# A change to a kernel

A Trainium2 kernel in Tile. Each change is traced through the code before it is run; then its result is given, and at the end why.

## The inputs

From the reference program:

~~~python
kernel_name = 'mk_conv_attn_hybrid_d2_conv_nchw384_d136e6'
~~~

The reference program's inputs, by name, type and shape:

~~~text
x: float32 [4, 384, 32, 32]
L0_conv_x_proj_weight: float32 [4, 44, 384]
L0_conv_dt_projs_weight: float32 [4, 384, 12]
L0_conv_dt_projs_bias: float32 [4, 384]
L0_conv_A_logs: float32 [1536, 16]
L0_conv_Ds: float32 [1536]
L0_conv_ln_weight: float32 [384]
L0_conv_ln_bias: float32 [384]
L1_attn_Wq: float32 [384, 384]
L1_attn_Wk: float32 [384, 384]
L1_attn_Wv: float32 [384, 384]
L1_ffn_gate_w: float32 [384, 4]
L1_ffn_gate_b: float32 [4]
L1_ffn_w1: float32 [4, 384, 1536]
L1_ffn_b1: float32 [4, 1536]
L1_ffn_w2: float32 [4, 1536, 384]
L1_ffn_b2: float32 [4, 384]
~~~

## The kernel

This version passes the check below.

~~~python
from contextlib import ExitStack
import concourse.bass as bass
import concourse.tile as tile
from concourse import mybir
from concourse.masks import make_identity
from concourse._compat import with_exitstack
F32 = mybir.dt.float32
AF = mybir.ActivationFunctionType
ALU = mybir.AluOpType
AX = mybir.AxisListType
PSUM = bass.MemoryType.PSUM
DRAM = bass.MemoryType.DRAM
P = 128
B = 4
C = 384
M = C // P
HW = 32
L = HW * HW
NH = L // 512
K = 4
N = 16
R = 12
E = 4
HID = 4 * C
NF = HID // P
BC0 = 32
XD = BC0 + 2 * N
NEG = -1.0e30
DJ = 32
NI = P // DJ
NQ = N // NI
NJ = P // DJ
NG = C // DJ
PAIRS = ((0, 2), (1, 3))
@with_exitstack
def hybrid_kernel(
    ctx: ExitStack,
    tc: tile.TileContext,
    x: bass.AP,
    w_x: bass.AP,
    w_dt: bass.AP,
    dt_bias: bass.AP,
    a_logs: bass.AP,
    d_skip: bass.AP,
    ln_w: bass.AP,
    ln_b: bass.AP,
    wq: bass.AP,
    wk: bass.AP,
    wv: bass.AP,
    gate_w: bass.AP,
    gate_b: bass.AP,
    w1: bass.AP,
    b1: bass.AP,
    w2: bass.AP,
    b2: bass.AP,
    group: bass.AP,
    out: bass.AP,
):
    nc = tc.nc
    const = ctx.enter_context(tc.tile_pool(name="const", bufs=1))
    dram = ctx.enter_context(tc.tile_pool(name="dram", bufs=1, space=DRAM))
    ident = const.tile([P, P], F32, tag="ident", name="ident")
    make_identity(nc, ident)
    mean_w = const.tile([P, P], F32, tag="mean_w", name="mean_w")
    nc.vector.memset(mean_w, 1.0 / C)
    eps = const.tile([P, 1], F32, tag="eps", name="eps")
    nc.vector.memset(eps, 1e-5)
    x1 = [dram.tile([P, M, L], F32, tag=f"x1_{b}", name=f"x1_{b}") for b in range(B)]
    def layernorm(psum, tmp, dst, src, name):
        mu = psum.tile([P, 512], F32, tag="pm", name=f"mu_{name}")
        for c in range(M):
            nc.tensor.matmul(mu, mean_w, src[:, c, :], start=(c == 0), stop=(c == M - 1))
        nc.vector.tensor_tensor(
            dst, src, mu.unsqueeze(1).to_broadcast([P, M, 512]), ALU.subtract
        )
        sq = tmp.tile([P, M, 512], F32, tag="ln_sq", name=f"sq_{name}")
        nc.scalar.activation(sq, dst, AF.Square)
        var = psum.tile([P, 512], F32, tag="pm", name=f"var_{name}")
        for c in range(M):
            nc.tensor.matmul(var, mean_w, sq[:, c, :], start=(c == 0), stop=(c == M - 1))
        rstd = tmp.tile([P, 512], F32, tag="ln_rstd", name=f"rstd_{name}")
        nc.scalar.activation(rstd, var, AF.Sqrt, bias=eps)
        nc.vector.reciprocal(rstd, rstd)
        nc.vector.tensor_tensor(
            dst, dst, rstd.unsqueeze(1).to_broadcast([P, M, 512]), ALU.mult
        )
    with ExitStack() as ph:
        wts = ph.enter_context(tc.tile_pool(name="s_w", bufs=1))
        one = ph.enter_context(tc.tile_pool(name="s_one", bufs=1))
        two = ph.enter_context(tc.tile_pool(name="s_two", bufs=2))
        bcp = ph.enter_context(tc.tile_pool(name="s_bc", bufs=3))
        dtp = ph.enter_context(tc.tile_pool(name="s_dt", bufs=6))
        hp = ph.enter_context(tc.tile_pool(name="s_h", bufs=4))
        scr = ph.enter_context(tc.tile_pool(name="s_scr", bufs=4, space=DRAM))
        ps_y = ph.enter_context(tc.tile_pool(name="s_psy", bufs=1, space=PSUM))
        ps_b = ph.enter_context(tc.tile_pool(name="s_psb", bufs=2, space=PSUM))
        ps_m = ph.enter_context(tc.tile_pool(name="s_psm", bufs=2, space=PSUM))
        def load_x(b):
            xn = one.tile([P, M, L], F32, tag="xn", name=f"xn_{b}")
            nc.sync.dma_start(xn, x[b].rearrange("(m p) l -> p m l", p=P))
            return xn
        first_x = load_x(0)
        grp = wts.tile([P, M, C], F32, tag="grp", name="grp")
        nc.scalar.dma_start(grp, group.rearrange("(c p) d -> p c d", p=P))
        wx = wts.tile([P, M, K, XD], F32, tag="wx", name="wx")
        nc.scalar.dma_start(wx, w_x.rearrange("(c p) k j -> p c k j", p=P))
        wdt = wts.tile([R, K, C], F32, tag="wdt", name="wdt")
        nc.scalar.dma_start(wdt, w_dt)
        dtb = wts.tile([P, K, M], F32, tag="dtb", name="dtb")
        nc.scalar.dma_start(dtb, dt_bias)
        lnw = wts.tile([P, M], F32, tag="lnw", name="lnw")
        nc.scalar.dma_start(lnw, ln_w)
        lnb = wts.tile([P, M], F32, tag="lnb", name="lnb")
        nc.scalar.dma_start(lnb, ln_b)
        dsk = wts.tile([P, M, K], F32, tag="dsk", name="dsk")
        nc.scalar.dma_start(dsk, d_skip)
        dsum = wts.tile([P, M], F32, tag="dsum", name="dsum")
        nc.vector.tensor_reduce(dsum, dsk, AX.X, ALU.add)
        a_raw = wts.tile([P, K * NG, N], F32, tag="a_raw", name="a_raw")
        for i in range(NI):
            nc.scalar.dma_start(
                a_raw[i * DJ : (i + 1) * DJ], a_logs.rearrange("(g d) n -> d g n", d=DJ)
            )
        a4 = wts.tile([P, K * NG, NQ], F32, tag="a4", name="a4")
        for i in range(NI):
            s = slice(i * DJ, (i + 1) * DJ)
            nc.vector.tensor_copy(
                a4[s], a_raw[s].rearrange("p g (q i) -> p g q i", i=NI)[:, :, :, i]
            )
        nc.scalar.activation(a4, a4, AF.Exp)
        nc.vector.tensor_scalar_mul(a4, a4, -1.0)
        sel = wts.tile([P, DJ], F32, tag="sel", name="sel")
        nc.vector.tensor_reduce(sel, ident.rearrange("p (i d) -> p d i", d=DJ), AX.X, ALU.add)
        def groupnorm(b, xn):
            st = two.tile([P, M, NH, 6], F32, tag="gn_st", name=f"gn_st_{b}")
            mv = two.tile([P, M, 2], F32, tag="gn_mv", name=f"gn_mv_{b}")
            for m in range(M):
                for h in range(NH):
                    nc.vector.bn_stats(st[:, m, h, :], xn[:, m, h * 512 : (h + 1) * 512])
                nc.vector.bn_aggr(mv[:, m, :], st[:, m].rearrange("p h s -> p (h s)"))
            def over_group(v, name):
                ps = ps_m.tile([P, 512], F32, tag="pm", name=f"gn_{name}_{b}")
                for m in range(M):
                    for c in range(M):
                        nc.tensor.matmul(
                            ps[:, m : m + 1],
                            grp[:, c, m * P : (m + 1) * P],
                            v[:, c : c + 1],
                            start=(c == 0),
                            stop=(c == M - 1),
                        )
                return ps[:, :M]
            mean_c = two.tile([P, M], F32, tag="gn_mc", name=f"gn_mc_{b}")
            nc.vector.tensor_copy(mean_c, mv[:, :, 0])
            mean = two.tile([P, M], F32, tag="gn_mean", name=f"gn_mean_{b}")
            nc.vector.tensor_copy(mean, over_group(mean_c, "mean"))
            dev = two.tile([P, M], F32, tag="gn_dev", name=f"gn_dev_{b}")
            nc.vector.tensor_sub(dev, mean_c, mean)
            nc.vector.tensor_mul(dev, dev, dev)
            nc.vector.tensor_add(dev, dev, mv[:, :, 1])
            rstd = two.tile([P, M], F32, tag="gn_rstd", name=f"gn_rstd_{b}")
            nc.scalar.activation(rstd, over_group(dev, "var"), AF.Sqrt, bias=eps)
            nc.vector.reciprocal(rstd, rstd)
            xt = one.tile([P, M, L], F32, tag="xt", name=f"xt_{b}")
            for m in range(M):
                nc.vector.tensor_scalar(
                    xn[:, m, :], xn[:, m, :], mean[:, m : m + 1], rstd[:, m : m + 1],
                    ALU.subtract, ALU.mult,
                )
                nc.scalar.copy(
                    xt[:, m, :].rearrange("p (w h) -> p w h", h=HW),
                    xn[:, m, :].rearrange("p (h w) -> p w h", w=HW),
                )
            return xt
        pend = {}
        def project_x(b, k):
            u = state[b][0] if k % 2 == 0 else state[b][1]
            xd = two.tile([XD, L], F32, tag=f"xd{k // 2}", name=f"xd_{b}_{k}")
            for h in range(NH):
                s = bass.ts(h, 512)
                ps = ps_m.tile([P, 512], F32, tag="pm", name=f"pxd_{b}_{k}_{h}")
                for c in range(M):
                    nc.tensor.matmul(
                        ps[:XD, :], wx[:, c, k, :], u[:, c, s], start=(c == 0), stop=(c == M - 1)
                    )
                nc.scalar.copy(xd[:, s], ps[:XD, :])
            rows = scr.tile([2, N, L], F32, tag="rows", name=f"rows_{b}_{k}")
            nc.sync.dma_start(rows.rearrange("j n l -> (j n) l"), xd[BC0:XD, :])
            dts = scr.tile([2, C, L], F32, tag="dts", name=f"dts_{b}_{k}")
            pend[b, k] = (u, xd, rows, dts)
        def project_dt(b, k, m):
            u, xd, rows, dts = pend[b, k]
            dt = two.tile([P, 2, L], F32, tag="dt", name=f"dt_{b}_{k}_{m}")
            for h in range(NH):
                s = bass.ts(h, 512)
                ps = ps_m.tile([P, 512], F32, tag="pm", name=f"pdt_{b}_{k}_{m}_{h}")
                nc.tensor.matmul(
                    ps, wdt[:, k, m * P : (m + 1) * P], xd[:R, s], start=True, stop=True
                )
                (nc.scalar.activation(dt[:, 0, s], ps, AF.Exp, bias=dtb[:, k, m : m + 1]), nc.scalar.activation(dt[:, 0, s], dt[:, 0, s], AF.Ln, bias=1.0))
            nc.vector.tensor_mul(dt[:, 1, :], dt[:, 0, :], u[:, m, :])
            nc.scalar.dma_start(
                dts[:, m * P : (m + 1) * P, :].rearrange("j p l -> p j l"), dt
            )
        def spread_dt(b, k, g):
            dts = pend[b, k][3]
            out_ = []
            for j, tag in enumerate(("dt4", "du4")):
                t = dtp.tile([P, L], F32, tag=tag, name=f"{tag}_{b}_{k}_{g}")
                src = dts[j, g * DJ : (g + 1) * DJ, :]
                src = bass.AP(tensor=src.tensor, offset=src.offset, ap=[[0, NI], *src.ap])
                nc.sync.dma_start(t, src)
                out_.append(t)
            return out_
        def spread_bc(b, k, m, q):
            rows = pend[b, k][2]
            bc = bcp.tile([P, 2, L], F32, tag="bc", name=f"bc_{b}_{k}_{m}_{q}")
            for j in range(2):
                src = rows[j, q * NI : (q + 1) * NI, :]
                src = bass.AP(
                    tensor=src.tensor, offset=src.offset, ap=[src.ap[0], [0, DJ], src.ap[1]]
                )
                nc.sync.dma_start(bc[:, j, :], src)
            return bc
        def unit(b, k, m, q, j, dt4, du4, bc, y, first, last):
            g = m * NJ + j
            step = -1 if k >= 2 else 1
            name = f"{b}_{k}_{g}_{q}"
            da = two.tile([P, L], F32, tag="da", name=f"da_{name}")
            nc.scalar.activation(da, dt4, AF.Exp, scale=a4[:, k * NG + g, q : q + 1])
            v = ps_b.tile([P, L], F32, tag="v", name=f"v_{name}")
            nc.vector.tensor_tensor(v, du4, bc[:, 0, :], ALU.mult)
            h = hp.tile([P, L], F32, tag="h", name=f"h_{name}")
            nc.vector.tensor_tensor_scan(
                h[:, ::step], da[:, ::step], v[:, ::step], 0.0, op0=ALU.mult, op1=ALU.add
            )
            nc.gpsimd.tensor_tensor(h, h, bc[:, 1, :], ALU.mult)
            for half in range(NH):
                s = bass.ts(half, 512)
                nc.tensor.matmul(
                    y[j * DJ : (j + 1) * DJ, s], sel, h[:, s], start=first, stop=last,
                    tile_position=(0, j * DJ),
                )
        state = {}
        def ready_image(b):
            xn = first_x if b == 0 else load_x(b)
            state[b] = (xn, groupnorm(b, xn))
        def finish(b, yb, xr):
            for h in range(NH):
                s = bass.ts(h, 512)
                layernorm(ps_m, one, yb[:, :, s], yb[:, :, s], f"l0_{b}_{h}")
            for m in range(M):
                nc.scalar.activation(
                    yb[:, m, :], yb[:, m, :], AF.Gelu,
                    bias=lnb[:, m : m + 1], scale=lnw[:, m : m + 1],
                )
                nc.vector.tensor_add(xr[:, m, :], xr[:, m, :], yb[:, m, :])
            nc.scalar.dma_start(x1[b], xr)
        def preparation(b, pair):
            todo = []
            if pair == 0:
                todo.append(lambda: ready_image(b))
            ks = PAIRS[pair]
            for k in ks:
                todo.append(lambda k=k: project_x(b, k))
            for m in range(M):
                for k in ks:
                    todo.append(lambda k=k, m=m: project_dt(b, k, m))
            return todo
        stages = [(b, pair) for b in range(B) for pair in range(2)]
        todo = []
        for f in preparation(*stages[0]):
            f()
        yb = {}
        xr = {}
        for si, (b, pair) in enumerate(stages):
            if si + 1 < len(stages):
                todo.extend(preparation(*stages[si + 1]))
            count = 0
            for m in range(M):
                y = ps_y.tile([P, L], F32, tag="y", name=f"y_{b}_{pair}_{m}")
                for k in PAIRS[pair]:
                    dt4 = [spread_dt(b, k, m * NJ + j) for j in range(NJ)]
                    for q in range(NQ):
                        bc = spread_bc(b, k, m, q)
                        for j in range(NJ):
                            unit(
                                b, k, m, q, j, *dt4[j], bc, y,
                                k == PAIRS[pair][0] and q == 0, k == PAIRS[pair][1] and q == NQ - 1,
                            )
                            count += 1
                            if count % 8 == 4 and todo:
                                todo.pop(0)()
                if pair == 0:
                    if m == 0:
                        yb[b] = one.tile([P, M, L], F32, tag="yb", name=f"yb_{b}")
                        xr[b] = one.tile([P, M, L], F32, tag="xr", name=f"xr_{b}")
                        nc.scalar.dma_start(xr[b], x[b].rearrange("(m p) l -> p m l", p=P))
                    nc.vector.scalar_tensor_tensor(
                        yb[b][:, m, :], state[b][0][:, m, :], dsum[:, m : m + 1], y,
                        ALU.mult, ALU.add,
                    )
                else:
                    v = yb[b][:, m, :].rearrange("p (h w) -> p h w", w=HW)
                    nc.vector.tensor_tensor(
                        v, v, y.rearrange("p (w h) -> p h w", h=HW), ALU.add
                    )
            if pair == 1:
                todo.insert(0, lambda b=b: finish(b, yb[b], xr[b]))
        for f in todo:
            f()
    keep = ctx.enter_context(tc.tile_pool(name="keep", bufs=1))
    t2 = keep.tile([P, M, B * L], F32, tag="t2", name="t2")
    with ExitStack() as ph:
        wts = ph.enter_context(tc.tile_pool(name="a_w", bufs=1))
        one = ph.enter_context(tc.tile_pool(name="a_one", bufs=1))
        two = ph.enter_context(tc.tile_pool(name="a_two", bufs=2))
        small = ph.enter_context(tc.tile_pool(name="a_small", bufs=4))
        ps_m = ph.enter_context(tc.tile_pool(name="a_psm", bufs=2, space=PSUM))
        ps_s = ph.enter_context(tc.tile_pool(name="a_pss", bufs=2, space=PSUM))
        ps_t = ph.enter_context(tc.tile_pool(name="a_pst", bufs=1, space=PSUM))
        ps_o = ph.enter_context(tc.tile_pool(name="a_pso", bufs=1, space=PSUM))
        wqkv = wts.tile([P, 3, M, C], F32, tag="wqkv", name="wqkv")
        for j, src in enumerate((wq, wk, wv)):
            nc.scalar.dma_start(wqkv[:, j], src.rearrange("(c p) d -> p c d", p=P))
        causal = wts.tile([P, P], F32, tag="causal", name="causal")
        nc.gpsimd.memset(causal, 0.0)
        nc.gpsimd.affine_select(
            out=causal, in_=causal, compare_op=ALU.is_ge, fill=NEG, base=0,
            pattern=[[-1, P]], channel_multiplier=1,
        )
        scale = float(C) ** -0.5
        def load_t(b):
            xb = two.tile([P, M, L], F32, tag="xb", name=f"xb_{b}")
            nc.sync.dma_start(xb, x1[b])
            return xb
        nxt = load_t(0)
        for b in range(B):
            xb = nxt
            if b + 1 < B:
                nxt = load_t(b + 1)
            xn = one.tile([P, M, L], F32, tag="axn", name=f"axn_{b}")
            for h in range(NH):
                s = bass.ts(h, 512)
                layernorm(ps_m, two, xn[:, :, s], xb[:, :, s], f"at_{b}_{h}")
            qt = one.tile([P, M, L], F32, tag="qt", name=f"qt_{b}")
            kt = one.tile([P, M, L], F32, tag="kt", name=f"kt_{b}")
            for j, dst in ((0, qt), (1, kt)):
                for m in range(M):
                    for h in range(NH):
                        s = bass.ts(h, 512)
                        ps = ps_m.tile([P, 512], F32, tag="pm", name=f"pqk_{b}_{j}_{m}_{h}")
                        for c in range(M):
                            nc.tensor.matmul(
                                ps, wqkv[:, j, c, m * P : (m + 1) * P], xn[:, c, s],
                                start=(c == 0), stop=(c == M - 1),
                            )
                        if j == 0:
                            nc.scalar.copy(dst[:, m, s], ps)
                        else:
                            nc.vector.tensor_copy(dst[:, m, s], ps)
            vt = one.tile([P, L // P, C], F32, tag="vt", name=f"vt_{b}")
            for i in range(L // P):
                ps = ps_m.tile([P, 512], F32, tag="pm", name=f"pv_{b}_{i}")
                for c in range(M):
                    nc.tensor.matmul(
                        ps[:, :C], xn[:, c, i * P : (i + 1) * P], wqkv[:, 2, c, :],
                        start=(c == 0), stop=(c == M - 1),
                    )
                nc.vector.tensor_copy(vt[:, i, :], ps[:, :C])
            for h in range(NH):
                pt = two.tile([P, L // P, 512], F32, tag="pt", name=f"pt_{b}_{h}")
                for q in range(4):
                    i = 4 * h + q
                    wd = (i + 1) * P
                    ss = ps_s.tile([P, L], F32, tag="ss", name=f"ss_{b}_{i}")
                    for o in range(0, wd, 512):
                        e = min(wd, o + 512)
                        for c in range(M):
                            nc.tensor.matmul(
                                ss[:, o:e], qt[:, c, i * P : (i + 1) * P], kt[:, c, o:e],
                                start=(c == 0), stop=(c == M - 1),
                            )
                    nc.vector.tensor_add(ss[:, i * P : wd], ss[:, i * P : wd], causal)
                    nb = small.tile([P, 1], F32, tag="nb", name=f"nb_{b}_{i}")
                    nc.vector.tensor_reduce(nb, ss[:, :wd], AX.X, ALU.max)
                    nc.vector.tensor_scalar_mul(nb, nb, -scale)
                    pr = two.tile([P, L], F32, tag="pr", name=f"pr_{b}_{i}")
                    rs = small.tile([P, 1], F32, tag="rs", name=f"rs_{b}_{i}")
                    nc.scalar.activation(
                        pr[:, :wd], ss[:, :wd], AF.Exp, bias=nb, scale=scale, accum_out=rs
                    )
                    nc.vector.reciprocal(rs, rs)
                    nc.vector.tensor_scalar_mul(pr[:, :wd], pr[:, :wd], rs)
                    for j0 in range(0, i + 1, 4):
                        nj = min(4, i + 1 - j0)
                        tp = ps_t.tile([P, 4, P], F32, tag="tp", name=f"tp_{b}_{i}_{j0}")
                        for j in range(nj):
                            nc.tensor.transpose(
                                tp[:, j, :], pr[:, (j0 + j) * P : (j0 + j + 1) * P], ident
                            )
                        nc.any.tensor_copy(
                            pt[:, j0 : j0 + nj, q * P : (q + 1) * P], tp[:, :nj, :]
                        )
                nj = 4 * h + 4
                for m in range(M):
                    po = ps_o.tile([P, 512], F32, tag="po", name=f"po_{b}_{h}_{m}")
                    for j in range(nj):
                        o = max(0, j - 4 * h) * P
                        nc.tensor.matmul(
                            po[:, o:], vt[:, j, m * P : (m + 1) * P], pt[:, j, o:],
                            start=(j == 0), stop=(j == nj - 1),
                        )
                    nc.vector.tensor_add(
                        t2[:, m, b * L + h * 512 : b * L + (h + 1) * 512],
                        xb[:, m, h * 512 : (h + 1) * 512], po,
                    )
    with ExitStack() as ph:
        one = ph.enter_context(tc.tile_pool(name="f_one", bufs=1))
        two = ph.enter_context(tc.tile_pool(name="f_two", bufs=2))
        wp = ph.enter_context(tc.tile_pool(name="f_w", bufs=2))
        hid = ph.enter_context(tc.tile_pool(name="f_h", bufs=4))
        ps_m = ph.enter_context(tc.tile_pool(name="f_psm", bufs=1, space=PSUM))
        ps_h = ph.enter_context(tc.tile_pool(name="f_psh", bufs=3, space=PSUM))
        ps_o = ph.enter_context(tc.tile_pool(name="f_pso", bufs=4, space=PSUM))
        gw = one.tile([P, M, E], F32, tag="gw", name="gw")
        nc.scalar.dma_start(gw, gate_w.rearrange("(c p) e -> p c e", p=P))
        gb = one.tile([P, E], F32, tag="gb", name="gb")
        nc.scalar.dma_start(gb, gate_b.partition_broadcast(P))
        b1s = one.tile([P, E, NF], F32, tag="b1s", name="b1s")
        nc.scalar.dma_start(b1s, b1)
        b2s = one.tile([P, E, M], F32, tag="b2s", name="b2s")
        nc.scalar.dma_start(b2s, b2)
        def load_expert(e):
            w1s = wp.tile([P, M, HID], F32, tag="w1s", name=f"w1s_{e}")
            nc.sync.dma_start(w1s, w1[e].rearrange("(c p) f -> p c f", p=P))
            w2s = wp.tile([P, NF, C], F32, tag="w2s", name=f"w2s_{e}")
            nc.sync.dma_start(w2s, w2[e].rearrange("(f p) d -> p f d", p=P))
            return w1s, w2s
        weights = {0: load_expert(0), 1: load_expert(1)}
        NT = B * L
        NC = NT // 512
        NTT = NT // P
        xn = one.tile([P, M, NT], F32, tag="fxn", name="fxn")
        sc = one.tile([P, NTT, E], F32, tag="sc", name="sc")
        for h in range(NC):
            s = bass.ts(h, 512)
            layernorm(ps_m, two, xn[:, :, s], t2[:, :, s], f"ff_{h}")
            pg = ps_h.tile([P, 512], F32, tag="ph", name=f"pg_{h}")
            for q in range(4):
                i = 4 * h + q
                for c in range(M):
                    nc.tensor.matmul(
                        pg[:, q * E : (q + 1) * E], xn[:, c, i * P : (i + 1) * P], gw[:, c, :],
                        start=(c == 0), stop=(c == M - 1),
                    )
            nc.vector.tensor_tensor(
                sc[:, 4 * h : 4 * h + 4, :],
                pg[:, : 4 * E].rearrange("p (q e) -> p q e", e=E),
                gb.unsqueeze(1).to_broadcast([P, 4, E]),
                ALU.add,
            )
        def spread(v):
            return v.unsqueeze(2).to_broadcast([P, NTT, E])
        red = one.tile([P, NTT], F32, tag="red", name="red")
        nc.vector.tensor_reduce(red, sc, AX.X, ALU.max)
        nc.vector.tensor_tensor(sc, sc, spread(red), ALU.subtract)
        nc.scalar.activation(sc, sc, AF.Exp)
        nc.vector.tensor_reduce(red, sc, AX.X, ALU.add)
        nc.vector.reciprocal(red, red)
        nc.vector.tensor_tensor(sc, sc, spread(red), ALU.mult)
        cnt = one.tile([P, NTT, E], F32, tag="cnt", name="cnt")
        cmp = one.tile([P, NTT, E], F32, tag="cmp", name="cmp")
        nc.vector.memset(cnt, 0.0)
        for d in range(E):
            other = sc[:, :, d : d + 1]
            if d > 0:
                nc.vector.tensor_tensor(
                    cmp[:, :, :d], other.to_broadcast([P, NTT, d]), sc[:, :, :d], ALU.is_gt
                )
                nc.vector.tensor_add(cnt[:, :, :d], cnt[:, :, :d], cmp[:, :, :d])
            if d < E - 1:
                nc.vector.tensor_tensor(
                    cmp[:, :, d + 1 :], other.to_broadcast([P, NTT, E - 1 - d]),
                    sc[:, :, d + 1 :], ALU.is_ge,
                )
                nc.vector.tensor_add(cnt[:, :, d + 1 :], cnt[:, :, d + 1 :], cmp[:, :, d + 1 :])
        mk = one.tile([P, NTT, E], F32, tag="mk", name="mk")
        nc.vector.scalar_tensor_tensor(mk, cnt, 1.5, sc, ALU.is_lt, ALU.mult)
        nc.vector.tensor_reduce(red, mk, AX.X, ALU.add)
        nc.vector.tensor_scalar_add(red, red, 1e-9)
        nc.vector.reciprocal(red, red)
        nc.vector.tensor_tensor(mk, mk, spread(red), ALU.mult)
        acc = {}
        def hidden(e, h, f):
            ph_ = ps_h.tile([P, 512], F32, tag="ph", name=f"ph_{e}_{h}_{f}")
            w1s = weights[e][0]
            for c in range(M):
                nc.tensor.matmul(
                    ph_, w1s[:, c, f * P : (f + 1) * P], xn[:, c, h * 512 : (h + 1) * 512],
                    start=(c == 0), stop=(c == M - 1),
                )
            ht = hid.tile([P, 512], F32, tag="ht", name=f"ht_{e}_{h}_{f}")
            nc.scalar.activation(ht, ph_, AF.Gelu, bias=b1s[:, e, f : f + 1])
            return ht
        def project(e, h, f, ht):
            w2s = weights[e][1]
            s = bass.ts(h, 512)
            if f == 0:
                acc["y"] = [
                    ps_o.tile([P, 512], F32, tag="po", name=f"fy_{e}_{h}_{m}") for m in range(M)
                ]
                pw = ps_m.tile([P, 512], F32, tag="pm", name=f"pw_{e}_{h}")
                for q in range(4):
                    nc.tensor.matmul(
                        pw[:, q * P : (q + 1) * P],
                        mk[:, 4 * h + q, e : e + 1].to_broadcast([P, P]), ident,
                        start=True, stop=True,
                    )
                acc["w"] = two.tile([P, 512], F32, tag="tw", name=f"tw_{e}_{h}")
                nc.vector.tensor_copy(acc["w"], pw)
            for m in range(M):
                nc.tensor.matmul(
                    acc["y"][m], w2s[:, f, m * P : (m + 1) * P], ht,
                    start=(f == 0), stop=(f == NF - 1),
                )
            if f == NF - 1:
                for m in range(M):
                    tmp = two.tile([P, 512], F32, tag="fo", name=f"fo_{e}_{h}_{m}")
                    nc.vector.scalar_tensor_tensor(
                        tmp, acc["y"][m], b2s[:, e, m : m + 1], acc["w"], ALU.add, ALU.mult
                    )
                    nc.gpsimd.tensor_tensor(t2[:, m, s], t2[:, m, s], tmp, ALU.add)
                if e == E - 1:
                    b, o = h // NH, (h % NH) * 512
                    nc.sync.dma_start(
                        out[b, :, o : o + 512].rearrange("(m p) l -> p m l", p=P), t2[:, :, s]
                    )
                if h == NC - 1 and e + 2 < E:
                    weights[e + 2] = load_expert(e + 2)
        pending = None
        for e in range(E):
            for h in range(NC):
                for f in range(NF):
                    ht = hidden(e, h, f)
                    if pending is not None:
                        project(*pending)
                    pending = (e, h, f, ht)
        project(*pending)
def kernel(**inputs):
    import numpy as np
    import concourse.bacc as bacc
    from concourse.bass_utils import run_bass_kernel_spmd
    g = {n: np.asarray(v) for n, v in inputs.items()}
    f32 = np.float32
    def tiled(v):
        v = v.reshape(*v.shape[:-1], -1, P)
        return np.moveaxis(v, -1, 0)
    wx = np.zeros((C, K, XD), f32)
    proj = np.transpose(g["L0_conv_x_proj_weight"], (2, 0, 1))
    wx[:, :, :R] = proj[:, :, :R]
    wx[:, :, BC0:] = proj[:, :, R:]
    channel = np.arange(C) // (C // 32)
    group = np.where(channel[:, None] == channel[None, :], f32(32.0 / C), f32(0.0)).astype(f32)
    arrays = {
        "x": g["x"].reshape(B, C, L),
        "w_x": wx,
        "w_dt": np.transpose(g["L0_conv_dt_projs_weight"], (2, 0, 1)),
        "dt_bias": tiled(g["L0_conv_dt_projs_bias"]),
        "a_logs": g["L0_conv_A_logs"],
        "d_skip": np.transpose(tiled(g["L0_conv_Ds"].reshape(K, C)), (0, 2, 1)),
        "ln_w": tiled(g["L0_conv_ln_weight"]),
        "ln_b": tiled(g["L0_conv_ln_bias"]),
        "wq": g["L1_attn_Wq"],
        "wk": g["L1_attn_Wk"],
        "wv": g["L1_attn_Wv"],
        "gate_w": g["L1_ffn_gate_w"],
        "gate_b": g["L1_ffn_gate_b"],
        "w1": g["L1_ffn_w1"],
        "b1": tiled(g["L1_ffn_b1"]),
        "w2": g["L1_ffn_w2"],
        "b2": tiled(g["L1_ffn_b2"]),
        "group": group,
    }
    nc = bacc.Bacc("TRN2", target_bir_lowering=False, num_devices=1)
    in_map, args = {}, []
    for name, a in arrays.items():
        a = np.ascontiguousarray(a)
        in_map[f"in_{name}"] = a
        args.append(
            nc.dram_tensor(f"in_{name}", a.shape, mybir.dt.from_np(a.dtype), kind="ExternalInput").ap()
        )
    args.append(nc.dram_tensor("out_0", (B, C, L), F32, kind="ExternalOutput").ap())
    with tile.TileContext(nc) as tc:
        hybrid_kernel(tc, *args)
    r = run_bass_kernel_spmd(nc, [in_map], core_ids=[0])
    return r.results[0]["out_0"].reshape(B, C, HW, HW)
~~~

## The check

Each version is built for the chip and then run in the instruction-level simulator with its race detector on. The run must end, and the outputs must be finite and agree with the reference within bounds. A version can fail by a data race, a semaphore race, a deadlock, NaN or inf, wrong values, a read of memory that it has not written, or a refusal by the build. The simulator fills memory that was never written with NaN and refuses most reads of bytes that still belong to an earlier tile. Tile gives a tile its slot at its first write; tiles of one tag take their slots in the order in which the code first writes them, while other ready work may be reordered; a deadlock over slots is found when the kernel is built. The race detector takes semaphore waits and drains, with what follows from them, as order. Queue order serves between TensorE's matmuls and transposes, except in the row-tile case below; on another engine it does not order a compute instruction's write after an earlier compute instruction's read, whatever the distance. It also counts as data races, when nothing orders them, two engines on one PSUM bank and 32-partition quadrant, reads included; two matmuls from different row tiles of one tiling mode into one bank and quadrant; and two Pool instructions in which different Q7 cores both read or both write the same 16 partitions, the cores being counted from each operand's start partition. A wait on an engine's compute instruction covers its earlier compute instructions. Most reads of SBUF or PSUM bytes last written under another tensor's name are refused, padding included.

## Change 1, to the kernel above

~~~diff
--- before.py
+++ after.py
@@ -91,6 +91,7 @@
         bcp = ph.enter_context(tc.tile_pool(name="s_bc", bufs=3))
         dtp = ph.enter_context(tc.tile_pool(name="s_dt", bufs=6))
         hp = ph.enter_context(tc.tile_pool(name="s_h", bufs=4))
+        dap = ph.enter_context(tc.tile_pool(name="s_da", bufs=3))
         scr = ph.enter_context(tc.tile_pool(name="s_scr", bufs=4, space=DRAM))
         ps_y = ph.enter_context(tc.tile_pool(name="s_psy", bufs=1, space=PSUM))
         ps_b = ph.enter_context(tc.tile_pool(name="s_psb", bufs=2, space=PSUM))
@@ -116,21 +117,24 @@
         nc.scalar.dma_start(dsk, d_skip)
         dsum = wts.tile([P, M], F32, tag="dsum", name="dsum")
         nc.vector.tensor_reduce(dsum, dsk, AX.X, ALU.add)
-        a_raw = wts.tile([P, K * NG, N], F32, tag="a_raw", name="a_raw")
+        a_raw = one.tile([P, K * NG, N], F32, tag="xt", name="a_raw")
         for i in range(NI):
-            nc.scalar.dma_start(
-                a_raw[i * DJ : (i + 1) * DJ], a_logs.rearrange("(g d) n -> d g n", d=DJ)
+            nc.scalar.dma_start(a_raw[i::NI], a_logs.rearrange("(g d) n -> d g n", d=DJ))
+        nc.scalar.activation(a_raw, a_raw, AF.Exp)
+        state_i = wts.tile([P, NI], F32, tag="state_i", name="state_i")
+        nc.vector.tensor_reduce(
+            state_i, ident.rearrange("p (d i) -> p i d", i=NI), AX.X, ALU.add
+        )
+        nc.vector.tensor_scalar_mul(state_i, state_i, -1.0)
+        a4 = wts.tile([P, K * NG, NQ], F32, tag="a4", name="a4")
+        nc.vector.memset(a4, 0.0)
+        for i in range(NI):
+            nc.vector.scalar_tensor_tensor(
+                a4, a_raw.rearrange("p g (q i) -> p g q i", i=NI)[:, :, :, i],
+                state_i[:, i : i + 1], a4, ALU.mult, ALU.add,
             )
-        a4 = wts.tile([P, K * NG, NQ], F32, tag="a4", name="a4")
-        for i in range(NI):
-            s = slice(i * DJ, (i + 1) * DJ)
-            nc.vector.tensor_copy(
-                a4[s], a_raw[s].rearrange("p g (q i) -> p g q i", i=NI)[:, :, :, i]
-            )
-        nc.scalar.activation(a4, a4, AF.Exp)
-        nc.vector.tensor_scalar_mul(a4, a4, -1.0)
         sel = wts.tile([P, DJ], F32, tag="sel", name="sel")
-        nc.vector.tensor_reduce(sel, ident.rearrange("p (i d) -> p d i", d=DJ), AX.X, ALU.add)
+        nc.vector.tensor_reduce(sel, ident.rearrange("p (d i) -> p d i", i=NI), AX.X, ALU.add)
         def groupnorm(b, xn):
             st = two.tile([P, M, NH, 6], F32, tag="gn_st", name=f"gn_st_{b}")
             mv = two.tile([P, M, 2], F32, tag="gn_mv", name=f"gn_mv_{b}")
@@ -208,7 +212,7 @@
             for j, tag in enumerate(("dt4", "du4")):
                 t = dtp.tile([P, L], F32, tag=tag, name=f"{tag}_{b}_{k}_{g}")
                 src = dts[j, g * DJ : (g + 1) * DJ, :]
-                src = bass.AP(tensor=src.tensor, offset=src.offset, ap=[[0, NI], *src.ap])
+                src = bass.AP(tensor=src.tensor, offset=src.offset, ap=[src.ap[0], [0, NI], src.ap[1]])
                 nc.sync.dma_start(t, src)
                 out_.append(t)
             return out_
@@ -217,30 +221,49 @@
             bc = bcp.tile([P, 2, L], F32, tag="bc", name=f"bc_{b}_{k}_{m}_{q}")
             for j in range(2):
                 src = rows[j, q * NI : (q + 1) * NI, :]
-                src = bass.AP(
-                    tensor=src.tensor, offset=src.offset, ap=[src.ap[0], [0, DJ], src.ap[1]]
-                )
+                src = bass.AP(tensor=src.tensor, offset=src.offset, ap=[[0, DJ], *src.ap])
                 nc.sync.dma_start(bc[:, j, :], src)
             return bc
-        def unit(b, k, m, q, j, dt4, du4, bc, y, first, last):
+        def front(t):
+            b, k, m, q, j = t["at"]
             g = m * NJ + j
-            step = -1 if k >= 2 else 1
-            name = f"{b}_{k}_{g}_{q}"
-            da = two.tile([P, L], F32, tag="da", name=f"da_{name}")
-            nc.scalar.activation(da, dt4, AF.Exp, scale=a4[:, k * NG + g, q : q + 1])
-            v = ps_b.tile([P, L], F32, tag="v", name=f"v_{name}")
-            nc.vector.tensor_tensor(v, du4, bc[:, 0, :], ALU.mult)
-            h = hp.tile([P, L], F32, tag="h", name=f"h_{name}")
+            name = t["name"] = f"{b}_{k}_{g}_{q}"
+            t["da"] = dap.tile([P, L], F32, tag="da", name=f"da_{name}")
+            nc.scalar.activation(t["da"], t["dt4"], AF.Exp, scale=a4[:, k * NG + g, q : q + 1])
+            t["v"] = ps_b.tile([P, L], F32, tag="v", name=f"v_{name}")
+            return nc.vector.tensor_tensor(t["v"], t["du4"], t["bc"][:, 0, :], ALU.mult)
+        def middle(t):
+            step = -1 if t["at"][1] >= 2 else 1
+            t["h"] = hp.tile([P, L], F32, tag="h", name=f"h_{t['name']}")
             nc.vector.tensor_tensor_scan(
-                h[:, ::step], da[:, ::step], v[:, ::step], 0.0, op0=ALU.mult, op1=ALU.add
+                t["h"][:, ::step], t["da"][:, ::step], t["v"][:, ::step], 0.0,
+                op0=ALU.mult, op1=ALU.add,
             )
-            nc.gpsimd.tensor_tensor(h, h, bc[:, 1, :], ALU.mult)
+        def back(t, after):
+            h, j = t["h"], t["at"][4]
+            product = nc.gpsimd.tensor_tensor(h, h, t["bc"][:, 1, :], ALU.mult)
+            if after is not None:
+                tc.add_manual_dep(
+                    product.ins, after.ins.name,
+                    mybir.DependencyInfo(mybir.DependencyClass.Sync, mybir.DependencyReason.DATA),
+                    reason="beside a scan",
+                )
             for half in range(NH):
                 s = bass.ts(half, 512)
                 nc.tensor.matmul(
-                    y[j * DJ : (j + 1) * DJ, s], sel, h[:, s], start=first, stop=last,
-                    tile_position=(0, j * DJ),
-                )
+                    t["y"][j * DJ : (j + 1) * DJ, s], sel, h[:, s],
+                    start=t["first"], stop=t["last"], tile_position=(0, j * DJ),
+                )
+            if t["then"] is not None:
+                t["then"]()
+        flow = []
+        def push(t):
+            flow.append(t)
+            done = front(t) if t is not None else None
+            if len(flow) > 2 and flow[-3] is not None:
+                back(flow[-3], done)
+            if len(flow) > 1 and flow[-2] is not None:
+                middle(flow[-2])
         state = {}
         def ready_image(b):
             xn = first_x if b == 0 else load_x(b)
@@ -277,6 +300,20 @@
             if si + 1 < len(stages):
                 todo.extend(preparation(*stages[si + 1]))
             count = 0
+            def evict(b=b, pair=pair, m=0, y=None):
+                if pair == 0:
+                    nc.vector.scalar_tensor_tensor(
+                        yb[b][:, m, :], state[b][0][:, m, :], dsum[:, m : m + 1], y,
+                        ALU.mult, ALU.add,
+                    )
+                    return
+                v = yb[b][:, m, :].rearrange("p (h w) -> p h w", w=HW)
+                nc.vector.tensor_tensor(v, v, y.rearrange("p (w h) -> p h w", h=HW), ALU.add)
+                if m == M - 1:
+                    todo.insert(0, lambda: finish(b, yb[b], xr[b]))
+            if pair == 0:
+                yb[b] = one.tile([P, M, L], F32, tag="yb", name=f"yb_{b}")
+                xr[b] = one.tile([P, M, L], F32, tag="xr", name=f"xr_{b}")
             for m in range(M):
                 y = ps_y.tile([P, L], F32, tag="y", name=f"y_{b}_{pair}_{m}")
                 for k in PAIRS[pair]:
@@ -284,29 +321,20 @@
                     for q in range(NQ):
                         bc = spread_bc(b, k, m, q)
                         for j in range(NJ):
-                            unit(
-                                b, k, m, q, j, *dt4[j], bc, y,
-                                k == PAIRS[pair][0] and q == 0, k == PAIRS[pair][1] and q == NQ - 1,
-                            )
+                            last = k == PAIRS[pair][1] and q == NQ - 1
+                            push(dict(
+                                at=(b, k, m, q, j), dt4=dt4[j][0], du4=dt4[j][1], bc=bc, y=y,
+                                first=k == PAIRS[pair][0] and q == 0, last=last,
+                                then=(lambda m=m, y=y: evict(m=m, y=y))
+                                if last and j == NJ - 1 else None,
+                            ))
                             count += 1
                             if count % 8 == 4 and todo:
                                 todo.pop(0)()
-                if pair == 0:
-                    if m == 0:
-                        yb[b] = one.tile([P, M, L], F32, tag="yb", name=f"yb_{b}")
-                        xr[b] = one.tile([P, M, L], F32, tag="xr", name=f"xr_{b}")
-                        nc.scalar.dma_start(xr[b], x[b].rearrange("(m p) l -> p m l", p=P))
-                    nc.vector.scalar_tensor_tensor(
-                        yb[b][:, m, :], state[b][0][:, m, :], dsum[:, m : m + 1], y,
-                        ALU.mult, ALU.add,
-                    )
-                else:
-                    v = yb[b][:, m, :].rearrange("p (h w) -> p h w", w=HW)
-                    nc.vector.tensor_tensor(
-                        v, v, y.rearrange("p (w h) -> p h w", h=HW), ALU.add
-                    )
-            if pair == 1:
-                todo.insert(0, lambda b=b: finish(b, yb[b], xr[b]))
+            if pair == 0:
+                nc.scalar.dma_start(xr[b], x[b].rearrange("(m p) l -> p m l", p=P))
+        push(None)
+        push(None)
         for f in todo:
             f()
     keep = ctx.enter_context(tc.tile_pool(name="keep", bufs=1))
~~~

### Trace

1. The hunks, in order.
 - New pool `s_da`, bufs=3; tag `da` moves there from `s_two` (bufs=2).
 - `a_raw` moves to tag `xt` of `s_one`; its DMAs write `a_raw[i::NI]`; Exp runs on `a_raw`; new `state_i` [128,4]; `a4` is a masked sum; `sel` uses the other grouping.
 - `spread_dt` and `spread_bc` swap the order of the broadcast and the real dimension.
 - `unit` splits into `front`, `middle`, `back`, joined by `push` and `flow`; a manual dependency goes from the Pool product to the `v` multiply.
 - The eviction of `y` becomes `evict`, called through `t["then"]`; `yb`, `xr` are created at the head of each pair-0 stage; the `xr` load moves to the end of pair 0; two `push(None)` follow the stages.

2. Partition layout. Is every operand on p = 4d+i? `spread_dt` iterates d (32), i (4, step 0), l, so channel d lands on 4d..4d+3. `spread_bc` iterates d (step 0), i, l, so row q*4+i lands on 4d+i. `a_raw[i::NI]` puts d on partition 4d+i in dim 0 of a DMA, and the four DMAs cover all 128 partitions. `state_i[p,i]` sums ident[p, 4d+i] over d, giving 1 where p%4 == i, then -1. `a4` becomes -exp(a_logs[.., 4q+i]) on p%4 == i, after a memset of 0. `sel[p,d]` is 1 where p//4 == d. The three views agree, and [128,48,4] matches on both inputs of the new `scalar_tensor_tensor`. Its tensors start at partition 0 in SBUF, so they are in the same quadrant.

3. Tag `xt`, one slot. `a_raw` takes 3072 B in a slot of 12288 B. Its last reader is the fourth `scalar_tensor_tensor`, written before `groupnorm` first writes `xt_0`. `xt` is written in full by three copies before `project_x` reads it. No circular need for the slot.

4. SBUF in bytes per partition. const 1056; weights 4608+3072+6144+224+768+128+32 = 14976; `s_one` 4*12288+6144+2048 = 57344; `s_two` 2*(320+4096+4096+8192) = 33408; bc 24576; dt4/du4 49152; h 16384; da 12288. Total 209184. The Trainium skill's SBUF page leaves about 208 KiB, so about 3,600 B remain. PSUM stays at 2+4+2 = 8 banks.

5. Pipeline slots. Push n runs front(n), back(n-2), middle(n-1). `v_n` needs the slot of `v_{n-2}`, read by middle in push n-1: clear with two. `da` lives over two pushes of three slots. `h_{n-1}` is written while `h_{n-2}` has just been used: four slots suffice. A `bc` lives two pushes beyond its group of four, and the third later one is written after that. `dt4`, `du4` are read in front only. Does `y`, with one slot, deadlock? The first write of the next `y` is back(first unit), in the third push of that m; the old `y` is evicted in the second push. Slots are assigned at first write, so the order closes.

6. Manual dependency. `after` is the `v` multiply of front(n), emitted before product(n-2). That multiply needs `v_{n-2}` released by middle(n-2), in push n-1, and nothing from the product. With the product as the waiting side there is no cycle. For `push(None)` `after` is None and is skipped.

7. The deferred eviction. Each last unit carries `then=(lambda m=m, y=y: evict(m=m, y=y))`. The lambda binds m and y; which `evict` does it call? The name `evict` is a local of `hybrid_kernel`, looked up at the call, and `def evict(b=b, pair=pair, ...)` rebinds it at the head of every stage.
 - Stage 0 (b=0, pair=0), m=0: the last unit is count 32; its back runs in push 34, still in stage 0. `evict` has pair=0: `yb[0][:,0,:]` is written. m=1 likewise.
 - Stage 0, m=2: the last unit is count 96; its back runs at the second push of stage 1. By then stage 1 has executed its `def`, with b=0, pair=1.
 - So `evict(m=2, y=y_0_0_2)` takes the pair-1 branch: `nc.vector.tensor_tensor(v, v, y..., ALU.add)` with v = `yb[0][:,2,:]`.

8. Who wrote `yb[0][:,2,:]` before that read? `yb_0` is created at the head of stage 0; its writers up to here are the pair-0 branches for m=0 and m=1, covering bytes 0..8191 of its 12288. The third block, 8192..12287, has no writer: the only line that would give it one is the pair-0 branch for m=2, which is not taken. It is the first tile of tag `yb`, whose slot had no earlier owner, so the bytes are unwritten and hold the simulator's NaN fill.

9. What follows. The same call has m == M-1, so it inserts `finish(0)` at the front of `todo`, popped at count 4 of stage 1. That applies layernorm to `yb[0]` with a NaN block; `mean_w` sums over partitions and all three blocks, so every channel of `x1[0]` would be NaN, and pair 1 of image 0 is not yet added.
 Stage 1's m=2 eviction runs in stage 2 with b=1, pair=0: it writes `yb[1][:,2]` from `state[1][0]` and the wrong image's `y`. `state[1]` exists, since `ready_image(1)` is popped in stage 1. A middle stage such as 3 repeats the fault by writing into image 2. Stage 7's last eviction runs in `push(None)` with the right binding, and `finish(3)` runs twice.

10. Do these wrong calls break the build first? `yb_1` is first written in stage 2 after all uses of `yb_0`; `xr_1` is loaded at the end of stage 2, after `finish(0)`; `xr_0` is loaded at the end of stage 0, before `finish(0)`. Shapes match in both branches. No slot cycle shows, and Tile orders the tracked accesses, so no race precedes it.

11. Weighing. The layout, the space, the slots and the dependency hold. The late lookup of `evict` is certain on every schedule: the second push of stage 1 reads a third of `yb_0` that nothing wrote. Wrong values in later images rank after it. NaN onward is the symptom of the same read, so the nearest alternative label is E; the forecast is the unwritten read.

Verdict before the run: it reads memory that it has not written, or goes out of bounds (chance of passing: 3 in 100).

### Result

The version read memory that it had not written, or went out of bounds.

~~~text
RuntimeError: Attempt to read data for sbuf tensor yb_0_283 (id: 37) accessed memory that's uninitialized
~~~

## Trying a fix

Steps 7 and 8 found this fault. The message's `yb_0_283` is the tile `yb_0`, whose third block nothing wrote when the wrong `evict` ran. The repair must keep the `evict` of the stage that queued the unit, so the lambda binds it beside `m` and `y`.

~~~diff
--- before.py
+++ after.py
@@ -326,5 +326,5 @@
                                 at=(b, k, m, q, j), dt4=dt4[j][0], du4=dt4[j][1], bc=bc, y=y,
                                 first=k == PAIRS[pair][0] and q == 0, last=last,
-                                then=(lambda m=m, y=y: evict(m=m, y=y))
+                                then=(lambda m=m, y=y, evict=evict: evict(m=m, y=y))
                                 if last and j == NJ - 1 else None,
                             ))
~~~

The default is evaluated in the queuing stage, so `y_0_0_2` takes the pair-0 branch and writes `yb[0][:, 2, :]` before pair 1 adds to it. `finish` is inserted once per image, ahead of its pop at count 4, and `xn_0` is still live at push 2 of stage 1. No tile or byte is added. A hidden race of the pipelined units over slots in later stages remains the main risk, but the slot orders counted in the trace hold. Chance of passing: 88 in 100.

The patched version passed the check.

The run confirms that binding `evict` with the unit removes the unwritten read, and that no second fault stood behind it in the simulator; the patched version was not run on a chip. The patch cures the fault, adds no ordering and gives up nothing of the change. A factory that takes `m`, `y` and the stage's `evict` as arguments and returns the `then` callable would serve as well; a per-stage function still called through the free name `evict` would not. The pop at count 4 holds for `finish` of images 0 to 2; `finish(3)` is inserted in the second `push(None)` and run by the final `for f in todo` loop. The fear of a slot race in later stages did not come true.

## Why change 1 failed

The deciding rule is Python's, seen in the code: a free name is resolved at the call, a default argument at the definition. Before the change the eviction stood inline in the loop over `m`, so it read `pair` and `b` in their own stage.

A chip would be harmed too (not run). The code drops the pair-0 initialisation of that block, adds onto leftover bytes, and later puts one image's sum into the next image's `yb`.

The trace in hindsight. The forecast was right, by the true cause. Step 7 decided it with the late lookup of `evict`, and step 8 found the missing writer. Recounted: 2*4*4 = 32 units per m, 96 per stage; unit 32 ends in push 34 and unit 96 in push 2 of stage 1; the SBUF sum is 209184 bytes. Step 6 took the direction of `tc.add_manual_dep` as an assumption; the patched version, with the same call, passes, so it makes no cycle. That pass also shows that the space suffices and that the `xt` and `y` slots make no deadlock. The second faults of step 9, the wrong image and the double `finish(3)`, have the same late lookup as their source and go with it.

To carry over. When a change defers work through a lambda into a later loop trip, check each free name in it, functions redefined per trip included, for its value at the call. Follow the last unit of one stage into the first pushes of the next.
